# A change to a kernel

A Trainium2 kernel in raw Bass. Each change is traced through the code before it is run; then its result is given, and at the end why.

## The inputs

The reference program's inputs, by name, type and shape:

~~~text
x: float32 [2048, 256]
adj: float32 [2048, 2048]
L0_gnn_Wq: float32 [256, 2048]
L0_gnn_Wk: float32 [256, 2048]
L0_gnn_Wv: float32 [256, 2048]
L0_gnn_Wout: float32 [2048, 256]
L1_gnn_W1: float32 [256, 64]
L1_gnn_W2: float32 [64, 64]
L1_gnn_W3: float32 [256, 64]
L1_gnn_U1: float32 [2, 256, 256]
L1_gnn_U2: float32 [2, 256, 256]
L1_gnn_U3: float32 [2, 256, 256]
L1_gnn_gamma: float32 [256]
L1_gnn_beta: float32 [256]
L2_gnn_W: float32 [256, 256]
L2_gnn_b: float32 [256]
L3_gnn_weight: float32 [256, 256]
~~~

## The kernel

This version passes the check below. Parts that the changes do not touch are left out, as marked.

~~~python
from contextlib import ExitStack
import concourse.bass as bass
from concourse import mybir
F32 = mybir.dt.float32
F16 = mybir.dt.float16
BF16 = mybir.dt.bfloat16
I32 = mybir.dt.int32
U32 = mybir.dt.uint32
ALU = mybir.AluOpType
ACT = mybir.ActivationFunctionType
X = mybir.AxisListType.X
ABSMAX = bass.bass_isa.ReduceOp.absmax
ds = bass.ds
P = 128
N, D, HEADS = 2048, 256, 8
T = N // P
KC = D // P
CH = N // (N // HEADS)
ROWS = N // HEADS
BANK = 512
MASKED = -1.0e6
FAR = -2.0 ** 100
H_SCALE = 16.0
P_SCALE = 32768.0
VW_SCALE = 2.0 ** -7
LN_EPS = 1e-5
LO_GAIN = 2048.0
DEG_SCALE = 0.25
A_SCALE = 64.0
X_SCALE = 1024.0
P_NUC = 0.9
G = 4
CUTS = (5, 7)
FIRST_AT, CLIP = 0.3, 0.1
# ... lines 35 to 41 stand in the diff
    def __call__(self, ins):
        self.note(ins)
        self.wait()
    def wait(self):
        self.engine.wait_ge(self.sem, self.base + self.n)
    def note(self, ins):
        self.n += 1
        ins.then_inc(self.sem, 1)
def nodes(ap):
    return ap.rearrange("(q p c) d -> p c q d", q=2, p=P, c=CH)
def permuted(ap):
    return ap.rearrange("p (r c) -> p c r", c=CH)
def in_order(ap):
    return ap.rearrange("d (q p c) -> d c q p", q=2, p=P, c=CH)
def normalize_stats(nc, eng, chain, x, stats, mv):
    for t in range(T):
        chain.note(nc.vector.bn_stats(stats[:, t, :], x[:, t, :]))
    chain.wait()
    for t in range(T):
        chain.note(nc.vector.bn_aggr(mv[:, t, :], stats[:, t, :]))
    chain.wait()
def build(nc, a, out):
    g = ExitStack()
    def sb(stack, name, shape, dt=F32):
        return stack.enter_context(nc.sbuf_tensor(name, shape, dt))
    def ps(stack, name, shape, dt=F32):
        return stack.enter_context(nc.psum_tensor(name, shape, dt))
    with g:
        def phase(run, *args, **kwargs):
            own = []
            def sem(name):
                own.append(nc.alloc_semaphore(name))
                return own[-1]
# ... lines 75 to 81 stand in the diff
        ident = sb(g, "ident", [P, P])
        am = sb(g, "am", [P, 4])
        winv = sb(g, "winv", [P, 4])
# ... lines 85 to 98 stand in the diff
            w1, w3 = sb(c, "w1", [P, KC, 64]), sb(c, "w3", [P, KC, 2, 64])
            w2 = sb(c, "w2", [64, 2, 64])
            gb = sb(c, "gamma_beta", [P, 2, D])
            Y = sb(c, "y", [P, T, D])
            XA = acc
            phase(prepare, a, deg, scales, ident, ident16, halfp, w1, w2, w3, gb, sc, acc, x_d)
            with ExitStack() as c1:
                Xp = [sb(c1, f"x_{n}", [P, T, D], F16) for n in ("hi", "lo")]
                Xf = [sb(c1, f"xf_{n}", [P, T, D], F16) for n in ("hi", "lo")]
                Xb = [sb(c1, f"xb_{n}", [P, T, D], F16) for n in ("hi", "lo")]
                QT, KT = sb(c1, "logit_q", [P, N]), sb(c1, "logit_k", [P, N])
                for step in range(2):
                    X_ = (Y, XA)[step]
                    phase(refresh, f"qk{step}", acc if step == 0 else XA, X_, ident, halfp, norm=(step == 0),
                          logits=(w1, w2, w3, QT, KT), parts=Xp, rows=X_SCALE)
                    phase(nucleus, f"nuc{step}", QT, KT, Xp, XA, ident,
                          ([a["L1_gnn_U1"][step], a["L1_gnn_U2"][step]] + [a["L1_gnn_U3"][0]] * step, at_d, scales, ident16, Y, sc,
                           Xp, Xf, Xb, step))
                phase(refresh, "u3", XA, XA, ident, halfp, weight=a["L1_gnn_U3"][1], onto=Y)
            phase(normalize_onto, "l1out", Y, halfp, gb, acc, x_d)
        with ExitStack() as c:
# ... lines 120 to 123 left out
            Hq = [sb(c, f"h_{n}", [P, T, D], F16) for n in ("hi", "lo")]
            phase(last_weights, a, ident, wT, bb, scales, l2_in, l3_in, l3_out)
            phase(refresh, "l2h", acc, H, ident, halfp, norm=True, parts=Hq, rows=l2_in[:, :], bias=(acc, bb), lo_gain=LO_GAIN)
            phase(diffuse, "l2d", at_d, ident, None, acc, Hq, DEG_SCALE, scales[:, 2, :], wT, LO_GAIN)
            phase(refresh, "l3h", acc, H, ident, halfp, norm=True, weight=a["L3_gnn_weight"], parts=Hq, rows=l3_in[:, :])
            phase(diffuse, "l3d", at_d, ident, ident16, acc, Hq, 1.0, l3_out[:, :], None, None)
        phase(finish, acc, out)
def setup(nc, sb, ps, sem, a, bias_d, acc, ident, am, winv, sc, halfp, WH, WL, hT_hi, hT_lo):
    w_loaded = [sem(f"{w}_loaded") for w in ("wq", "wk", "wv", "wout")]
    x_loaded, rest_loaded = sem("x_loaded"), sem("rest_loaded")
    dve, pool = sem("setup_dve"), sem("setup_pool")
    extremes, largest, powers, w_hi, stats_done = sem("extremes"), sem("largest"), sem("powers"), sem("w_hi"), sem("stats_done")
    rstd_done, centred, rectified, h_tp, h_hi, h_lo = (sem(s) for s in ("rstd_done", "centred", "rectified", "h_tp", "h_hi", "h_lo"))
    ident_made = sem("ident_made")
    with ExitStack() as c:
# ... lines 139 to 146 left out
        with block:
            @block.sync
            def _(sp):
# ... lines 150 to 152 left out
                sp.dma_start(wo[:, :, :], a["L0_gnn_Wout"].rearrange("(t p) d -> p t d", p=P)).then_inc(w_loaded[3], 16)
# ... lines 154 to 159 left out
            def _(pl):
                nc.gpsimd.memset(ident[:, :], 0.0).then_inc(pool, 1)
# ... lines 162 to 172 left out
            def _(v):
# ... lines 174 to 186 left out
                link.wait()
# ... lines 188 to 190 left out
                nc.vector.reciprocal(winv[:, :], am[:, :]).then_inc(powers, 1)
# ... lines 192 to 198 left out
                for n in range(3):
                    v.wait_ge(w_hi, n + 1)
                    link(nc.vector.scalar_tensor_tensor(out=WL[n][:, :, :], in0=stage[n][:, :, :], scalar=winv[:, n:n + 1],
                                                        in1=WH[n][:, :, :], op0=ALU.mult, op1=ALU.subtract))
                for b in range(2 * T // 4):
                    k, t0 = b % KC, b // KC * BANK
                    v.wait_ge(h_hi, b + 1)
                    nc.vector.tensor_tensor(hT_lo[:, k, t0:t0 + BANK], tp[b % 2][:, :], hT_hi[:, k, t0:t0 + BANK],
                                            ALU.subtract).then_inc(h_lo, 1)
            @block.scalar
            def _(s):
                for t in range(T):
                    s.wait_ge(centred, t + 1)
                    nc.scalar.activation(hx[:, t, :], hx[:, t, :], ACT.Relu, scale=H_SCALE).then_inc(rectified, 1)
                s.wait_ge(powers, 1)
                for n in range(3):
                    nc.scalar.activation(WH[n][:, :, :], stage[n][:, :, :], ACT.Copy, scale=winv[:, n:n + 1]).then_inc(w_hi, 1)
                for b in range(2 * T // 4):
                    k, t0 = b % KC, b // KC * BANK
                    s.wait_ge(h_tp, b + 1)
                    nc.scalar.activation(hT_hi[:, k, t0:t0 + BANK], tp[b % 2][:, :], ACT.Copy).then_inc(h_hi, 1)
            @block.tensor
            def _(pe):
                pe.wait_ge(ident_made, 1)
                pe.wait_ge(rectified, T)
                for b in range(2 * T // 4):
                    k, t0 = b % KC, b // KC * 4
                    if b >= 2:
                        pe.wait_ge(h_lo, b - 1)
# ... lines 228 to 341 stand in the diff
        "exped", "hi", "lo", "hi_turned", "lo_turned", "av_done", "av_free", "chain", "ready"))
    bias_par = [bias_loaded, sem("att_bias_loaded1")]
    BANKS_FREE, VW_FREE, READS_FREE, AV_FREE, PT_FREE, LO_FREE = 4, 2, 4, 2, 2, 1
    PER_HEAD, KQV, PER_VW = 32, 24, 8
    wo_rows = wout.rearrange("(h k p) d -> h p k d", k=KC, p=P)
    with ExitStack() as c:
        VT = [sb(c, f"vT_{n}", [P, KC, N], F16) for n in ("hi", "lo")]
        QT = [sb(c, f"qT_{n}", [P, KC, N], F16) for n in ("hi", "lo")]
        KT = [sb(c, f"kT_{n}", [P, KC, N], F16) for n in ("hi", "lo")]
# ... lines 351 to 362 stand in the diff
        bank = [L[b // 2][:, b % 2 * BANK:(b % 2 + 1) * BANK] for b in range(4)]
        kinds = [(1, KT), (0, QT), (2, VT), None]
        def m0(par): return small[:, par, 0:1]
        def m1(par): return small[:, par, 1:2]
        def nb(par): return small[:, par, 2:3]
        def ssum(par): return small[:, par, 3:4]
        def masked(par): return small[:, par, 4:5]
        def r(par): return small[:, par, 5:6]
        block = nc.Block()
        with block:
            @block.sync
            def _(sp):
                def bias(t, par):
                    sp.dma_start(B[par][:, :], bias_d[ds(t, 1), :, :].rearrange("a p m -> p (a m)")).then_inc(bias_par[par], 16)
# ... lines 377 to 384 left out
                def item(i, after, par):
                    sp.wait_ge(logits_read, 2 * i + 2 + READS_FREE)
                    bias(after, par)
                    turned(i, par)
                def items(h):
                    with sp.Fori(0, T // 2 - 1) as j:
# ... lines 391 to 394 left out
                def weights(h):
                    sp.wait_ge(wo_lo_s, h + 1)
                    sp.dma_start(wo_st[:, :, :], wo_rows[ds(h, 1), :, :, :].rearrange("a p k d -> p (a k) d")).then_inc(wo_loaded, 16)
# ... lines 398 to 407 left out
            def _(pe):
                def project(h, n):
                    kind = kinds[n]
                    with pe.Fori(0, 2) as u:
                        if n == 0:
                            pe.wait_ge(logits_read, 32 * h + READS_FREE)
# ... lines 414 to 416 left out
                        for b in range(4):
                            if kind is None:
# ... lines 419 to 421 left out
                                for m in range(2):
                                    o = VP[b % 2][:, m * D:(m + 1) * D]
                                    for k in range(KC):
                                        for w, x in ((0, 0), (0, 1), (1, 0)):
                                            last = nc.tensor.matmul(o, VT[w][:, k, ds((4 * u + b) * 2 * P + m * P, P)], WO[x][:, k, :],
                                                                    start=(k == 0 and w == x == 0), stop=(k == 1 and w == 1))
                            else:
                                pe.wait_ge(bank_free, KQV * h + 8 * n + 4 * u + b + 1)
                                for m in range(2):
                                    o = bank[b][:, m * ROWS:(m + 1) * ROWS]
                                    for k in range(KC):
                                        for w, x in ((0, 0), (0, 1), (1, 0)):
                                            W = (WH, WL)[w][kind[0]]
                                            hT = (hT_hi, hT_lo)[x]
                                            last = nc.tensor.matmul(o, W[:, k, ds((4 * u + b) * D + m * P, P)], hT[:, k, ds(h * ROWS, ROWS)],
                                                                    start=(k == 0 and w == x == 0), stop=(k == 1 and w == 1))
                            last.then_inc(proj, 1)
                def qk(i, t, first=None):
                    if first is not None:
                        pe.wait_ge(bank_free, KQV * (first + 1) + BANKS_FREE)
                    for half in range(2):
                        pe.wait_ge(logits_read, 2 * i + half + READS_FREE - 1)
                        for b in range(2):
                            o = L[half][:, b * BANK:(b + 1) * BANK]
                            c0 = half * 2 * BANK + b * BANK
                            for k in range(KC):
                                for w, x in ((0, 0), (0, 1), (1, 0)):
                                    last = nc.tensor.matmul(o, QT[w][:, k, ds(t * P, P)], KT[x][:, k, c0:c0 + BANK],
                                                            start=(k == 0 and w == x == 0), stop=(k == 1 and w == 1))
                        last.then_inc(scores, 1)
                def av(i, par, h):
# ... lines 453 to 456 left out
                    for m in range(T):
                        for w, x in ((0, 0), (0, 1), (1, 0)):
                            last = nc.tensor.matmul(AV[par][:, :], PT[par][w][:, m, :], VW[x][:, m, :],
                                                    start=(m == 0 and w == x == 0), stop=(m == T - 1 and w == 1))
                    last.then_inc(av_done, 1)
# ... lines 462 to 490 left out
            def _(s):
                def exp(i, par):
                    s.wait_ge(maxed, i + 1)
                    nc.scalar.activation(masked(par), nb(par), ACT.Exp, bias=minus[:, 0:1], scale=1.0)
                    nc.scalar.activation(E[par][:, :], E[par][:, :], ACT.Exp, bias=nb(par), scale=sc[:, 0:1],
                                         accum_out=ssum(par)).then_inc(exped, 1)
# ... lines 497 to 499 left out
                    nc.scalar.activation(EH[:, :], E[par][:, :], ACT.Copy, scale=P_SCALE).then_inc(hi_s, 1)
                def evacuate(h, n):
                    with s.Fori(0, 2) as u:
                        for b in range(4):
                            s.wait_ge(proj, PER_HEAD * h + 8 * n + 4 * u + b + 1)
                            source, to = batch(n, u, b)
                            nc.scalar.activation(to[0], source, ACT.Copy, scale=VW_SCALE if n == 3 else 1.0).then_inc(proj_hi, 1)
                def begin(h):
                    s.wait_ge(wo_loaded, 16 * (h + 1))
                    nc.scalar.activation(WO[0][:, :, :], wo_st[:, :, :], ACT.Copy, scale=winv[:, 3:4]).then_inc(wo_hi_s, 1)
# ... lines 510 to 514 left out
                def items(h):
                    with s.Fori(0, T // 2 - 1) as j:
# ... lines 517 to 519 left out
                with s.Fori(0, HEADS - 1) as h:
# ... lines 521 to 524 left out
            def _(v):
                nc.vector.memset(minus[:, :], MASKED).then_inc(bank_free, BANKS_FREE)
                nc.vector.memset(small[:, :, :], 0.0).then_inc(wo_lo_s, 1)
                v.wait_ge(wo_lo_s, 1)
                v.wait_ge(bank_free, BANKS_FREE)
                nc.vector.memset(small[:, :, :], 0.0).then_inc(logits_read, READS_FREE)
                v.wait_ge(logits_read, READS_FREE)
                nc.vector.memset(small[:, :, :], 0.0).then_inc(vw_free, VW_FREE)
                v.wait_ge(vw_free, VW_FREE)
                nc.vector.memset(small[:, :, :], 0.0).then_inc(av_free, AV_FREE)
                v.wait_ge(av_free, AV_FREE)
                nc.vector.memset(small[:, :, :], 0.0).then_inc(av_done, PT_FREE)
                v.wait_ge(av_done, PT_FREE)
                nc.vector.memset(small[:, :, :], 0.0).then_inc(lo_s, LO_FREE)
                v.wait_ge(lo_s, LO_FREE)
# ... lines 540 to 558 stand in the diff
                    v.wait_ge(hi_s, i + 1)
                    v.wait_ge(lo_turned, 16 * i + 16)
# ... lines 561 to 567 stand in the diff
                def add(i, t, par, link):
                    link.wait()
                    v.wait_ge(av_done, i + 1 + PT_FREE)
                    nc.vector.scalar_tensor_tensor(out=acc[:, ds(t, 1), :].rearrange("p a d -> p (a d)"), in0=AV[par][:, :], scalar=r(par),
                                                   in1=acc[:, ds(t, 1), :].rearrange("p a d -> p (a d)"),
                                                   op0=ALU.mult, op1=ALU.add).then_inc(av_free, 1)
                def evacuate(h, n):
                    with v.Fori(0, 2) as u:
                        for b in range(4):
                            v.wait_ge(proj_hi, PER_HEAD * h + 8 * n + 4 * u + b + 1)
                            source, to = batch(n, u, b)
                            nc.vector.scalar_tensor_tensor(out=to[1], in0=source, scalar=VW_SCALE if n == 3 else 1.0, in1=to[0],
                                                           op0=ALU.mult, op1=ALU.subtract).then_inc(vw_free if n == 3 else bank_free, 1)
                def weights(h):
                    v.wait_ge(wo_hi_s, h + 1)
                    nc.vector.scalar_tensor_tensor(out=WO[1][:, :, :], in0=wo_st[:, :, :], scalar=winv[:, 3:4], in1=WO[0][:, :, :],
                                                   op0=ALU.mult, op1=ALU.subtract).then_inc(wo_lo_s, 1)
# ... lines 585 to 605 stand in the diff
                    evacuate(h + 1, 0)
                    lo(T * h + T - 1, 1, link)
# ... lines 608 to 618 stand in the diff
                add(T * HEADS - 1, T - 1, 1, link)
def prepare(nc, sb, ps, sem, a, deg, scales, ident, ident16, halfp, w1, w2, w3, gb, sc, acc, x_d):
    loaded, stored, dve, bases, powed, vec_done, spread, ratios, largest = (sem("prep_" + s) for s in (
        "loaded", "stored", "dve", "bases", "powed", "vec", "spread", "ratios", "largest"))
    with ExitStack() as c:
        row = sb(c, "gamma_beta_row", [1, 2 * D])
        ones = sb(c, "ones_row", [1, P])
        base = sb(c, "deg_base", [P, 2, T])
        zero = sb(c, "deg_zero", [P, T])
        ratio, top = sb(c, "deg_ratio", [P, T]), sb(c, "deg_ratio_top", [P, 2])
        bc = ps(c, "gamma_beta_ps", [P, 2 * D])
        block = nc.Block()
        with block:
            @block.sync
            def _(sp):
                sp.dma_start(row[:, 0:D], a["L1_gnn_gamma"].rearrange("(a d) -> a d", a=1)).then_inc(loaded, 16)
                sp.dma_start(row[:, D:2 * D], a["L1_gnn_beta"].rearrange("(a d) -> a d", a=1)).then_inc(loaded, 16)
                sp.dma_start(w1[:, :, :], a["L1_gnn_W1"].rearrange("(k p) n -> p k n", p=P)).then_inc(loaded, 16)
                for n in range(2):
                    sp.dma_start(w3[:, :, n, :], a["L1_gnn_W3"].rearrange("(k p) n -> p k n", p=P)).then_inc(loaded, 16)
                    sp.dma_start(w2[:, n, :], a["L1_gnn_W2"]).then_inc(loaded, 16)
                sp.dma_start(x_d, acc[:, :, :]).then_inc(stored, 16)
                sp.wait_ge(loaded, 16 * 7)
                sp.wait_ge(stored, 16)
            @block.vector
            def _(v):
                link = Chain(v, dve)
                link(nc.vector.memset(ones[:, :], 1.0))
                link(nc.vector.tensor_scalar(ident16[:, :], ident[:, :], A_SCALE, None, ALU.mult))
# ... lines 648 to 651 left out
                nc.vector.tensor_reduce(top[:, 0:1], ratio[:, :], X, ALU.max).then_inc(ratios, 1)
# ... lines 653 to 662 left out
                nc.vector.reciprocal(sc[:, 6:7], sc[:, 7:8]).then_inc(vec_done, 1)
                v.wait_ge(loaded, 16 * 7)
# ... lines 665 to 668 left out
            def _(pl):
                pl.wait_ge(bases, 1)
                for n in range(2):
                    last = nc.gpsimd.tensor_tensor(scales[:, 2 + n, :], base[:, n, :], halfp[:, :], ALU.pow)
                last.then_inc(powed, 1)
# ... lines 674 to 676 left out
            def _(pe):
                pe.wait_ge(loaded, 16 * 7)
                pe.wait_ge(dve, 1)
                nc.tensor.matmul(bc[:, :], ones[:, :], row[:, :], start=True, stop=True).then_inc(spread, 1)
def last_weights(nc, sb, ps, sem, a, ident, wT, bb, scales, l2_in, l3_in, l3_out):
    loaded, turned, copied, one, dve, extreme, largest = (
        sem("lastw_" + s) for s in ("loaded", "turned", "copied", "one", "dve", "extreme", "largest"))
    with ExitStack() as c:
# ... lines 685 to 689 left out
        with block:
            @block.sync
            def _(sp):
                sp.dma_start(w3[:, :, :], a["L3_gnn_weight"].rearrange("(k p) n -> p k n", p=P)).then_inc(loaded, 16)
                sp.dma_start(w0[:, :, :], a["L2_gnn_W"].rearrange("(k p) n -> p k n", p=P)).then_inc(loaded, 16)
                sp.dma_start(row[:, :], a["L2_gnn_b"].rearrange("(a d) -> a d", a=1)).then_inc(loaded, 16)
                sp.wait_ge(loaded, 48)
            @block.tensor
            def _(pe):
                pe.wait_ge(loaded, 48)
# ... lines 700 to 709 left out
            def _(v):
# ... lines 711 to 713 left out
                v.wait_ge(loaded, 48)
# ... lines 715 to 717 left out
                nc.vector.tensor_copy(wT[:, :, :].rearrange("p k d -> p (k d)"), tp[:, :]).then_inc(copied, 1)
                nc.vector.tensor_copy(bb[:, :], bc[:, :]).then_inc(copied, 1)
# ... lines 720 to 725 left out
def normalize_onto(nc, sb, ps, sem, name, src, halfp, gb, add, stored):
    stats_done, rstd_done, dve, scaled, shifted, loaded, summed = (
        sem(f"{name}_{s}") for s in ("stats_done", "rstd_done", "dve", "scaled", "shifted", "loaded", "summed"))
    with ExitStack() as c:
        stats, mv, rstd = sb(c, name + "_stats", [P, T, 6]), sb(c, name + "_mv", [P, T, 2]), sb(c, name + "_rstd", [P, T])
        block = nc.Block()
        with block:
            @block.sync
            def _(sp):
                sp.dma_start(add[:, :, :], stored).then_inc(loaded, 16)
            @block.gpsimd
            def _(pl):
                pl.wait_ge(stats_done, 1)
                nc.gpsimd.tensor_tensor(rstd[:, :], rstd[:, :], halfp[:, :], ALU.pow).then_inc(rstd_done, 1)
                pl.wait_ge(loaded, 16)
# ... lines 741 to 743 left out
            def _(v):
# ... lines 745 to 752 left out
                for t in range(T):
                    v.wait_ge(shifted, t + 1)
                    nc.vector.scalar_tensor_tensor(out=add[:, t, :], in0=src[:, t, :], scalar=rstd[:, t:t + 1], in1=add[:, t, :],
                                                   op0=ALU.mult, op1=ALU.add).then_inc(summed, 1)
def refresh(nc, sb, ps, sem, name, src, dst, ident, halfp, norm=False, weight=None, onto=None, logits=None,
            parts=None, rows=None, bias=None, lo_gain=None):
    (stats_done, rstd_done, dve, centred, ready, tp_s, xt_s, prod_s, u_read, q_s, q_read, w_loaded, scaled, biased, w2_s, w2_read) = (
        sem(f"{name}_{s}") for s in ("stats_done", "rstd_done", "dve", "centred", "ready", "turned", "xT", "product", "u_read",
                                     "qk", "qk_read", "w_loaded", "scaled", "biased", "w2", "w2_read"))
    QUAD = 4
    QUADS = T // QUAD
    turn = weight is not None or logits is not None
    with ExitStack() as c:
# ... lines 766 to 769 left out
        if turn:
            xT = [sb(c, f"{name}_xT{n}", [P, KC, BANK]) for n in range(2)]
            TP = [[ps(c, f"{name}_tp{n}{k}", [P, BANK]) for k in range(KC)] for n in range(2)]
        if weight is not None:
            W = sb(c, name + "_w", [P, KC, D])
            U = [ps(c, f"{name}_u{n}", [P, BANK]) for n in range(2)]
# ... lines 776 to 780 left out
        with block:
            if weight is not None:
                @block.sync
                def _(sp):
                    sp.dma_start(W[:, :, :], weight.rearrange("(k p) d -> p k d", p=P)).then_inc(w_loaded, 16)
# ... lines 786 to 794 left out
            if turn:
                @block.tensor
                def _(pe):
                    def turned(b):
# ... lines 799 to 802 left out
                        for k in range(KC):
                            for m in range(QUAD):
                                last = nc.tensor.transpose(TP[b % 2][k][:, m * P:(m + 1) * P], dst[:, QUAD * b + m, k * P:(k + 1) * P], ident[:, :])
                        last.then_inc(tp_s, 1)
                    def products(b):
                        pe.wait_ge(xt_s, KC * (b + 1))
                        x = xT[b % 2]
                        if weight is not None:
                            if b:
                                pe.wait_ge(u_read, QUAD * b)
                            for m in range(QUAD):
                                for k in range(KC):
                                    last = nc.tensor.matmul(U[m // 2][:, m % 2 * D:(m % 2 + 1) * D], x[:, k, m * P:(m + 1) * P], W[:, k, :],
                                                            start=(k == 0), stop=(k == 1))
                        if logits is not None:
                            if b:
                                pe.wait_ge(q_read, 2 * b)
                            for o, w in ((Q, w1[:, :, :]), (K, w3x)):
                                for k in range(KC):
                                    last = nc.tensor.matmul(o[:, :], w[:, k, :], x[:, k, :], start=(k == 0), stop=(k == 1))
# ... lines 823 to 836 left out
            def _(s):
                for b in range(QUADS + 2):
# ... lines 839 to 848 left out
                    if parts and b >= 2:
                        for t in range(QUAD * (b - 2), QUAD * (b - 1)):
# ... lines 851 to 854 left out
                            nc.scalar.activation(rest[:, t, :], dst[:, t, :], ACT.Copy,
                                                 scale=rows if isinstance(rows, float) else rows[:, t:t + 1]).then_inc(scaled, 1)
# ... lines 857 to 903 left out
def diffuse(nc, sb, ps, sem, name, at_d, ident, ident16, target, parts, scale, rows, weight, lo_gain):
# ... lines 905 to 907 left out
    FREE = 2
    with ExitStack() as c:
        AT = [sb(c, f"{name}_at{n}", [P, 2, T, P], F16) for n in range(2)]
# ... lines 911 to 913 left out
        PR = [ps(c, f"{name}_pr{m}", [P, BANK]) for m in range(2)]
        TP = [ps(c, f"{name}_tp{n}", [P, BANK]) for n in range(2)]
        UP = [ps(c, f"{name}_up{n}", [P, BANK]) for n in range(2)]
        block = nc.Block()
        with block:
# ... lines 919 to 926 left out
            def _(pe):
                def multiply(t, b, half):
# ... lines 929 to 931 left out
                    for o, pairs in enumerate([[(0, 0), (1, 0)] + [(0, 1)] * (1 - low_sum), [(0, 1)] * low_sum]):
                        for m in range(T if pairs else 0):
                            for x, y in pairs:
                                last = nc.tensor.matmul(PR[b][:, o * D:(o + 1) * D], AT[b][:, x, m, :], parts[y][:, m, :],
                                                        start=(m == 0 and (x, y) == pairs[0]),
                                                        stop=(ident16 is None and m == T - 1 and (x, y) == pairs[-1]))
                    if ident16 is not None:
                        for y, part in enumerate(parts):
                            last = nc.tensor.matmul(PR[b][:, 0:D], ident16[:, :], part[:, ds(t, 1), :].rearrange("p a d -> p (a d)"),
                                                    start=False, stop=(y == 1))
                    last.then_inc(prod, 1)
                def weigh(t, b):
# ... lines 944 to 947 left out
                    for k in range(KC):
                        last = nc.tensor.transpose(TP[b][:, k * P:(k + 1) * P], xs[b][:, k * P:(k + 1) * P], ident[:, :])
                    last.then_inc(tp_s, 1)
                    pe.wait_ge(xt_s, t + 1)
                    for k in range(KC):
                        last = nc.tensor.matmul(UP[b][:, 0:D], xT[b][:, k * P:(k + 1) * P], weight[:, k, :], start=(k == 0), stop=(k == 1))
# ... lines 954 to 964 left out
            def _(s):
                def scale_rows(t, b):
                    s.wait_ge(prod, t + 1)
                    s.wait_ge(u_free, t + 1)
                    nc.scalar.activation(xs[b][:, :], PR[b][:, 0:D], ACT.Relu if weight is None else ACT.Copy,
                                         scale=rsc[:, 0, ds(t, 1)]).then_inc(xs_s if lo_gain is None else first_s, 1)
# ... lines 971 to 1017 left out
def nucleus(nc, sb, ps, sem, name, QT, KT, parts, out, ident, diffusion):
    weights, at_d, scales, ident16, y, sc, Xp, Xf, Xb, step = diffusion
# ... lines 1020 to 1029 left out
    RING = (4, 1)[step]
    with ExitStack() as c:
# ... lines 1032 to 1034 left out
        listed, spare = sb(c, name + "_listed", [P, G, 8]), sb(c, name + "_spare", [P, G, 8])
        void = junk[:, 0:N].bitcast(BF16).rearrange("p (a n) -> p a n", a=2)
        PT = [sb(c, f"{name}_pT{n}", [P, T, P], F16) for n in ("hi", "lo")]
# ... lines 1038 to 1040 left out
        small = sb(c, name + "_small", [P, 12, G])
# ... lines 1042 to 1055 left out
        los, his = ([sb(c, f"{name}_{w}{n}", [P, G]) for n in range(2)] for w in ("lo", "hi"))
# ... lines 1057 to 1059 left out
        U = sb(c, name + "_u", [P, FACTORS, KC, D])
# ... lines 1061 to 1063 left out
        L = [ps(c, f"{name}_l{n}", [P, N]) for n in range(2)]
        TP = [L[1][:, n * BANK:(n + 1) * BANK] for n in range(2)]
        SP = L[1][:, 3 * BANK:4 * BANK]
        PR = [L[1][:, 2 * BANK:2 * BANK + D], SP[:, 0:D]]
        DIFFUSED = ((6, 11, 15), (5, 9, 13))[step]
        b_, M, R, tstar, top8, done, x_, y_, z_, Gt, t_, short = (small[:, k, :] for k in range(12))
# ... lines 1070 to 1072 left out
        with block:
# ... lines 1074 to 1083 left out
            def _(pe):
                def diffuse_tile(t):
# ... lines 1086 to 1092 left out
                    for n, (rows, _) in enumerate(jobs):
# ... lines 1094 to 1098 left out
                        for part in rows:
                            last = nc.tensor.matmul(o, ident16[:, :], part[:, t, :], start=False, stop=(part is rows[1]))
                        last.then_inc(s_prod, 1)
                    pe.wait_ge(xs_s, 2 * t + 2)
                    for r in range(2):
                        for k in range(KC):
                            last = nc.tensor.transpose(TP[0][:, r * D + k * P:r * D + (k + 1) * P], xs[:, t % RING, r, k * P:(k + 1) * P], ident[:, :])
# ... lines 1106 to 1311 left out
                def link(ins):
                    v.drain()
                def together(*instructions):
                    v.drain()
                def peak(g, k):
                    i = G * g + k
                    v.wait_ge(scores, i + 1)
                    nc.vector.tensor_reduce(nmax[:, i:i + 1], scores_in(i)[:, :], X, ALU.max, negate=True).then_inc(peaked, 1)
# ... lines 1320 to 1681 left out
    stored = sem("out_stored")
# ... lines 1683 to 1691 left out
def kernel(**inputs):
# ... lines 1693 to 1698 left out
    for name in _INS:
        a = _np.ascontiguousarray(inputs[name])
        arrays[f"in_{name}_dram"] = a
        args[name] = nc.dram_tensor(f"in_{name}_dram", a.shape, _mybir.dt.from_np(a.dtype), kind="ExternalInput").ap()
# ... lines 1703 to 1706 left out
~~~

## The check

Each version is built for the chip and then run in the instruction-level simulator with its race detector on. The run must end, and the outputs must be finite and agree with the reference within bounds. A version can fail by a data race, a semaphore race, a deadlock, NaN or inf, wrong values, a read of memory that it has not written, or a refusal by the build. The simulator fills memory that was never written with NaN and refuses most reads of bytes that still belong to an earlier tile. The race detector takes semaphore waits and drains, with what follows from them, as order. Queue order serves between TensorE's matmuls and transposes, except in the row-tile case below; on another engine it does not order a compute instruction's write after an earlier compute instruction's read, whatever the distance. It also counts as data races, when nothing orders them, two engines on one PSUM bank and 32-partition quadrant, reads included; two matmuls from different row tiles of one tiling mode into one bank and quadrant; and two Pool instructions in which different Q7 cores both read or both write the same 16 partitions, the cores being counted from each operand's start partition. A wait on an engine's compute instruction covers its earlier compute instructions. Most reads of SBUF or PSUM bytes last written under another tensor's name are refused, padding included.

## Change 1, to the kernel above

~~~diff
--- before.py
+++ after.py
@@ -35,7 +35,6 @@
 BELOW_LOW = 0.02
 AIM = 3.0
 TOP_BITS = float(0x3F802000)
-BW = N + 8
 class Chain:
     def __init__(self, engine, sem, base=0):
         self.engine, self.sem, self.base, self.n = engine, sem, base, 0
@@ -75,7 +74,7 @@
             run(nc, sb, ps, sem, *args, **kwargs)
             nc.clear_and_free_semaphores(own)
             nc.all_engine_barrier()
-        bias_d = nc.dram_tensor("bias_scratch", (T, P, BW), F32, kind="Internal").ap()
+        bias_d = nc.dram_tensor("bias_scratch", (T, P, N), F32, kind="Internal").ap()
         at_d = nc.dram_tensor("adjT_scratch", (T, P, 2 * N), F16, kind="Internal").ap()
         x_d = nc.dram_tensor("x_scratch", (P, T, D), F32, kind="Internal").ap()
         acc = sb(g, "acc", [P, T, D])
@@ -85,14 +84,15 @@
         sc = sb(g, "sc", [P, 8])
         halfp = sb(g, "halfp", [P, T])
         deg = sb(g, "deg", [P, 2, T])
+        row_mask = sb(g, "row_mask", [P, 2, T + 1])
         with ExitStack() as c:
             WH = [sb(c, f"w{n}_hi", [P, KC, N], F16) for n in "qkv"]
             WL = [sb(c, f"w{n}_lo", [P, KC, N], F16) for n in "qkv"]
             hT_hi = sb(c, "hT_hi", [P, KC, N], F16)
             hT_lo = sb(c, "hT_lo", [P, KC, N], F16)
             phase(setup, a, bias_d, acc, ident, am, winv, sc, halfp, WH, WL, hT_hi, hT_lo)
-            phase(adjacency, a["adj"], bias_d, at_d, sc, ident, deg)
-            phase(attend, a["L0_gnn_Wout"], bias_d, acc, ident, winv, sc, WH, WL, hT_hi, hT_lo)
+            phase(adjacency, a["adj"], bias_d, at_d, sc, ident, deg, row_mask)
+            phase(attend, a["L0_gnn_Wout"], bias_d, acc, ident, winv, sc, WH, WL, hT_hi, hT_lo, row_mask)
         scales = sb(g, "scales", [P, 4, T])
         ident16 = sb(g, "ident16", [P, P], BF16)
         with ExitStack() as c:
@@ -228,114 +228,117 @@
                     for t in range(4):
                         last = nc.tensor.transpose(tp[b % 2][:, t * P:(t + 1) * P], hx[:, t0 + t, k * P:(k + 1) * P], ident[:, :])
                     last.then_inc(h_tp, 1)
-def adjacency(nc, sb, ps, sem, adj, bias_d, at_d, sc, ident, deg):
-    loaded = [sem(f"adj_loaded{q}") for q in range(2)]
-    (doubled, zeroed, made, dve, tposed, hi_done, lo_done, summed) = (
-        sem("adj_" + s) for s in ("doubled", "zeroed", "made", "dve", "tposed", "hi", "lo", "summed"))
+def adjacency(nc, sb, ps, sem, adj, bias_d, at_d, sc, ident, deg, row_mask):
+    loaded = [sem(f"adj_loaded{u}") for u in range(4)]
+    (copied, zeroed, made, dve, tposed, hi_done, lo_done, summed) = (
+        sem("adj_" + s) for s in ("copied", "zeroed", "made", "dve", "tposed", "hi", "lo", "summed"))
     stored = [sem(f"bias_stored{q}") for q in range(2)]
     at_stored = [sem(f"at_stored{q}") for q in range(2)]
     rows = adj.rearrange("(q p c) m -> c q p m", q=2, p=P, c=CH)
+    AHEAD = 4
+    HALF = N // 2
     with ExitStack() as c:
-        A = [sb(c, f"adj_rows{q}", [P, N]) for q in range(2)]
-        W = [sb(c, f"adj_twice{q}", [P, N]) for q in range(2)]
+        A = [sb(c, f"adj_rows{u}", [P, N]) for u in range(AHEAD)]
+        W = [sb(c, f"adj_permuted{q}", [P, N]) for q in range(2)]
         E = sb(c, "adj_zero", [P, N])
-        masks = sb(c, "adj_masks", [P, 1])
-        B = [sb(c, f"adj_bias{q}", [P, BW]) for q in range(2)]
+        count = sb(c, "adj_count", [P, T])
+        B = [sb(c, f"adj_bias{q}", [P, N]) for q in range(2)]
         AT = [sb(c, f"adjT{q}", [P, 2, T, P], F16) for q in range(2)]
         col = sb(c, "col_parts", [P, T, T])
-        twice = sb(c, "row_twice", [P, T])
-        TP = [ps(c, f"adj_tp{n}", [P, BANK]) for n in range(4)]
+        TP = [ps(c, f"adj_tp{q}", [P, N]) for q in range(2)]
         FREE = 2
         block = nc.Block()
         with block:
             @block.sync
             def _(sp):
-                def store(i, q):
-                    sp.wait_ge(made, 2 * i + q + 1 + FREE)
-                    sp.dma_start(bias_d[ds(2 * i + q, 1), :, :].rearrange("a p m -> p (a m)"), B[q][:, :]).then_inc(stored[q], 16)
-                    sp.wait_ge(lo_done, 8 * i + 4 * q + 4 + 4)
-                    sp.dma_start(at_d[ds(2 * i + q, 1), :, :].rearrange("a p m -> p (a m)"),
+                def store(i, u):
+                    n, q, turn = AHEAD * i + u, u % 2, 2 * i + u // 2
+                    sp.wait_ge(made, n + 1 + FREE)
+                    sp.dma_start(bias_d[ds(n, 1), :, :].rearrange("a p m -> p (a m)"), B[q][:, :]).then_inc(stored[q], 16)
+                    sp.wait_ge(lo_done, 2 * n + 2 + 2 * FREE)
+                    sp.dma_start(at_d[ds(n, 1), :, :].rearrange("a p m -> p (a m)"),
                                  AT[q][:, :, :, :].rearrange("p x m n -> p (x m n)")).then_inc(at_stored[q], 16)
-                for q in range(2):
-                    sp.dma_start(A[q][:, :], rows[0, q, :, :]).then_inc(loaded[q], 16)
-                with sp.Fori(0, CH) as i:
-                    for q in range(2):
-                        store(i, q)
+                for u in range(AHEAD):
+                    sp.dma_start(A[u][:, :], rows[u // 2, u % 2, :, :]).then_inc(loaded[u], 16)
+                with sp.Fori(0, T // AHEAD) as i:
+                    for u in range(AHEAD):
+                        store(i, u)
                 for q in range(2):
                     sp.wait_ge(stored[q], 16 * CH + 16)
                     sp.wait_ge(at_stored[q], 16 * CH + 16)
             @block.tensor
             def _(pe):
-                with pe.Fori(0, CH) as i:
-                    for q in range(2):
-                        pe.wait_ge(loaded[q], 16 * i + 16)
-                        rows_q = permuted(A[q][:, :])
-                        for b in range(4):
-                            pe.wait_ge(lo_done, 8 * i + 4 * q + b + 1)
-                            for m in range(4):
-                                t = 4 * b + m
-                                last = nc.tensor.transpose(TP[b][:, m * P:(m + 1) * P], rows_q[:, t // 2, t % 2 * P:(t % 2 + 1) * P], ident[:, :])
+                with pe.Fori(0, T // AHEAD) as i:
+                    for u in range(AHEAD):
+                        n, q = AHEAD * i + u, u % 2
+                        pe.wait_ge(loaded[u], 16 * i + 16)
+                        rows_u = permuted(A[u][:, :])
+                        for h in range(2):
+                            pe.wait_ge(lo_done, 2 * n + h + 1)
+                            for t in range(T // 2 * h, T // 2 * (h + 1)):
+                                last = nc.tensor.transpose(TP[q][:, t * P:(t + 1) * P], rows_u[:, t // 2, t % 2 * P:(t % 2 + 1) * P], ident[:, :])
                             last.then_inc(tposed, 1)
+            def half(x, h):
+                return x[:, T // 2 * h:T // 2 * (h + 1), :].rearrange("p a b -> p (a b)")
             @block.scalar
             def _(s):
-                def tile(i, q):
-                    s.wait_ge(loaded[q], 16 * i + 16)
-                    s.wait_ge(made, 2 * i + q + 1)
-                    nc.scalar.activation(W[q][:, :], A[q][:, :], ACT.Copy, scale=sc[:, 2:3],
-                                         accum_out=twice[:, ds(2 * i + q, 1)]).then_inc(doubled, 1)
-                    s.wait_ge(at_stored[q], 16 * i + 16)
-                    for b in range(4):
-                        s.wait_ge(tposed, 8 * i + 4 * q + b + 1)
-                        nc.scalar.activation(AT[q][:, 0, 4 * b:4 * b + 4, :].rearrange("p a b -> p (a b)"), TP[b][:, :], ACT.Copy,
+                def tile(i, u):
+                    n, q, turn = AHEAD * i + u, u % 2, 2 * i + u // 2
+                    s.wait_ge(loaded[u], 16 * i + 16)
+                    s.wait_ge(made, n + 1)
+                    nc.scalar.activation(W[q][:, :].rearrange("p (c r) -> p c r", c=CH), permuted(A[u][:, :]), ACT.Copy,
+                                         accum_out=deg[:, 0, ds(n, 1)]).then_inc(copied, 1)
+                    s.wait_ge(at_stored[q], 16 * turn + 16)
+                    for h in range(2):
+                        s.wait_ge(tposed, 2 * n + h + 1)
+                        nc.scalar.activation(half(AT[q][:, 0, :, :], h), TP[q][:, HALF * h:HALF * (h + 1)], ACT.Copy,
                                              scale=A_SCALE).then_inc(hi_done, 1)
-                with s.Fori(0, CH - 1) as i:
-                    for q in range(2):
-                        tile(i, q)
-                        s.wait_ge(doubled, 2 * i + q + 1)
-                        s.wait_ge(zeroed, 2 * i + q + 1)
-                        s.dma_start(A[q][:, :], rows[ds(i + 1, 1), q, :, :].rearrange("a p m -> p (a m)")).then_inc(loaded[q], 16)
-                for q in range(2):
-                    tile(CH - 1, q)
+                with s.Fori(0, T // AHEAD - 1) as i:
+                    for u in range(AHEAD):
+                        tile(i, u)
+                        s.wait_ge(copied, AHEAD * i + u + 1)
+                        s.dma_start(A[u][:, :], rows[ds(2 * i + 2 + u // 2, 1), u % 2, :, :].rearrange("a p m -> p (a m)")).then_inc(loaded[u], 16)
+                for u in range(AHEAD):
+                    tile(T // AHEAD - 1, u)
             @block.vector
             def _(v):
-                for q in range(2):
-                    nc.vector.memset(B[q][:, N:BW], 0.0).then_inc(made, 1)
+                nc.vector.memset(count[:, :], 0.0).then_inc(made, FREE)
                 v.wait_ge(made, FREE)
                 for q in range(2):
-                    nc.vector.memset(B[q][:, N:BW], 0.0).then_inc(stored[q], 16)
+                    nc.vector.memset(count[:, :], 0.0).then_inc(stored[q], 16)
                     v.wait_ge(stored[q], 16)
-                    nc.vector.memset(B[q][:, N:BW], 0.0).then_inc(at_stored[q], 16)
+                    nc.vector.memset(count[:, :], 0.0).then_inc(at_stored[q], 16)
                     v.wait_ge(at_stored[q], 16)
-                nc.vector.memset(B[0][:, N:BW], 0.0).then_inc(lo_done, 4)
-                v.wait_ge(lo_done, 4)
-                with v.Fori(0, CH) as i:
-                    link = Chain(v, dve, i * 16)
-                    for q in range(2):
-                        v.wait_ge(stored[q], 16 * i + 16)
-                        v.wait_ge(loaded[q], 16 * i + 16)
-                        nc.vector.tensor_scalar(E[:, :], A[q][:, :], 0.0, FAR, ALU.is_equal, ALU.mult).then_inc(zeroed, 1)
-                        v.wait_ge(zeroed, 2 * i + q + 1)
-                        v.wait_ge(doubled, 2 * i + q + 1)
-                        link.note(nc.vector.scalar_tensor_tensor(out=B[q][:, 0:N].rearrange("p (c r) -> p c r", c=CH),
-                                                                 in0=permuted(E[:, :]), scalar=0.0, in1=permuted(W[q][:, :]),
-                                                                 op0=ALU.add, op1=ALU.add, accum_out=masks[:, :]))
-                        for b in range(4):
-                            v.wait_ge(hi_done, 8 * i + 4 * q + b + 1)
-                            link.note(nc.vector.tensor_reduce(col[:, 4 * b:4 * b + 4, ds(2 * i + q, 1)].rearrange("p m a -> p (m a)"),
-                                                              TP[b][:, :].rearrange("p (m n) -> p m n", m=4), X, ALU.add))
-                            nc.vector.scalar_tensor_tensor(out=AT[q][:, 1, 4 * b:4 * b + 4, :].rearrange("p a b -> p (a b)"), in0=TP[b][:, :],
-                                                           scalar=A_SCALE, in1=AT[q][:, 0, 4 * b:4 * b + 4, :].rearrange("p a b -> p (a b)"),
+                nc.vector.memset(count[:, :], 0.0).then_inc(lo_done, 2 * FREE)
+                v.wait_ge(lo_done, 2 * FREE)
+                with v.Fori(0, T // AHEAD) as i:
+                    for u in range(AHEAD):
+                        n, q, turn = AHEAD * i + u, u % 2, 2 * i + u // 2
+                        v.wait_ge(copied, n + 1)
+                        v.wait_ge(made, n + FREE)
+                        nc.vector.tensor_scalar(E[:, :], W[q][:, :], 0.0, FAR, ALU.is_equal, ALU.mult).then_inc(zeroed, 1)
+                        v.wait_ge(zeroed, n + 1)
+                        v.wait_ge(stored[q], 16 * turn + 16)
+                        nc.vector.scalar_tensor_tensor(out=B[q][:, :], in0=W[q][:, :], scalar=sc[:, 2:3], in1=E[:, :],
+                                                       op0=ALU.mult, op1=ALU.add, accum_out=count[:, ds(n, 1)]).then_inc(made, 1)
+                        for h in range(2):
+                            v.wait_ge(hi_done, 2 * n + h + 1)
+                            nc.vector.tensor_reduce(col[:, T // 2 * h:T // 2 * (h + 1), ds(n, 1)].rearrange("p m a -> p (m a)"),
+                                                    TP[q][:, HALF * h:HALF * (h + 1)].rearrange("p (m n) -> p m n", n=P), X, ALU.add)
+                            nc.vector.scalar_tensor_tensor(out=half(AT[q][:, 1, :, :], h), in0=TP[q][:, HALF * h:HALF * (h + 1)],
+                                                           scalar=A_SCALE, in1=half(AT[q][:, 0, :, :], h),
                                                            op0=ALU.mult, op1=ALU.subtract).then_inc(lo_done, 1)
-                        link.wait()
-                        link(nc.vector.tensor_scalar(masks[:, :], masks[:, :], 1.0 / FAR, None, ALU.mult))
-                        link(nc.vector.scalar_tensor_tensor(out=B[q][:, N + 1:N + 2], in0=masks[:, :], scalar=0.5, in1=masks[:, :],
-                                                            op0=ALU.is_ge, op1=ALU.mult))
-                        link(nc.vector.tensor_scalar(B[q][:, N:N + 1], B[q][:, N + 1:N + 2], 0.0, FAR, ALU.is_equal, ALU.mult))
-                        nc.vector.tensor_scalar(B[q][:, N:N + 1], B[q][:, N:N + 1], sc[:, 3:4], None, ALU.add).then_inc(made, 1)
-                v.wait_ge(lo_done, 4 * T + 4)
+                link = Chain(v, dve)
+                v.wait_ge(lo_done, 2 * T + 2 * FREE)
                 nc.vector.tensor_reduce(deg[:, 1, :], col[:, :, :], X, ALU.add).then_inc(summed, 1)
-                nc.vector.tensor_scalar(deg[:, 0, :], twice[:, :], sc[:, 0:1], 0.5, ALU.mult, ALU.mult).then_inc(summed, 1)
-def attend(nc, sb, ps, sem, wout, bias_d, acc, ident, winv, sc, WH, WL, hT_hi, hT_lo):
+                v.wait_ge(made, T + FREE)
+                link(nc.vector.tensor_scalar(count[:, :], count[:, :], 1.0 / FAR, None, ALU.mult))
+                link(nc.vector.scalar_tensor_tensor(out=row_mask[:, 1, 0:T], in0=count[:, :], scalar=0.5, in1=count[:, :],
+                                                    op0=ALU.is_ge, op1=ALU.mult))
+                link(nc.vector.tensor_scalar(row_mask[:, 0, 0:T], row_mask[:, 1, 0:T], 0.0, FAR, ALU.is_equal, ALU.mult))
+                link(nc.vector.tensor_scalar(row_mask[:, 0, 0:T], row_mask[:, 0, 0:T], sc[:, 3:4], None, ALU.add))
+                link(nc.vector.tensor_copy(row_mask[:, :, T], row_mask[:, :, 0]))
+def attend(nc, sb, ps, sem, wout, bias_d, acc, ident, winv, sc, WH, WL, hT_hi, hT_lo, row_mask):
     (wo_loaded, wo_hi_s, wo_lo_s, proj, proj_hi, bank_free, vw_free, scores, logits_read, bias_loaded, maxed, exped,
      hi_s, lo_s, hi_turned, lo_turned, av_done, av_free, chain, ready) = (sem("att_" + s) for s in (
         "wo_loaded", "wo_hi", "wo_lo", "proj", "proj_hi", "bank_free", "vw_free", "scores", "logits_read", "bias_loaded", "maxed",
@@ -351,12 +354,12 @@
         VW = [sb(c, f"vw_{n}", [P, T, D], F16) for n in ("hi", "lo")]
         WO = [sb(c, f"wo_{n}", [P, KC, D], F16) for n in ("hi", "lo")]
         wo_st = sb(c, "wo_stage", [P, KC, D])
-        B = [sb(c, f"bias{n}", [P, BW]) for n in range(2)]
+        B = [sb(c, f"bias{n}", [P, N]) for n in range(2)]
         E = [sb(c, f"e{n}", [P, N]) for n in range(2)]
         EH, EL = (sb(c, f"e_{n}", [P, N], F16) for n in ("hi", "lo"))
         PT = [[sb(c, f"pT{q}_{n}", [P, T, P], F16) for n in ("hi", "lo")] for q in range(2)]
         small = sb(c, "att_small", [P, 2, 8])
-        minus = sb(c, "minus", [P, 1])
+        minus, spare = sb(c, "minus", [P, 1]), sb(c, "att_spare", [P, 1])
         L = [ps(c, f"logits{n}", [P, 2 * BANK]) for n in range(2)]
         VP = [ps(c, f"vw_ps{n}", [P, BANK]) for n in range(2)]
         AV = [ps(c, f"av{n}", [P, D]) for n in range(2)]
@@ -540,19 +543,24 @@
                 for turned in (hi_turned, lo_turned):
                     nc.vector.memset(small[:, :, :], 0.0).then_inc(turned, 16)
                     v.wait_ge(turned, 16)
-                def peak(i, par, half, link):
+                def masks(t, par, link):
+                    link.note(nc.vector.tensor_copy(small[:, par, 6:8], row_mask[:, :, ds(t, 1)].rearrange("p x a -> p (x a)")))
+                def peak(i, t, par, half, link):
                     v.wait_ge(scores, 2 * i + half + 1)
                     if half == 0:
                         v.wait_ge(bias_par[par], 8 * (i - par) + 16)
-                    link.note(nc.vector.tensor_copy(small[:, par, 6 + half:7 + half], B[par][:, N + 1 - half:N + 2 - half]))
+                    if half == 0:
+                        link.note(nc.vector.tensor_copy(spare[:, :], minus[:, :]))
+                    else:
+                        masks(t + 1, 1 - par, link)
                     cols = slice(half * 2 * BANK, (half + 1) * 2 * BANK)
                     return nc.vector.tensor_tensor_reduce(
-                        E[par][:, cols], L[half][:, :], B[par][:, cols], 1.0, (B[par][:, N:N + 1], m0(par))[half],
+                        E[par][:, cols], L[half][:, :], B[par][:, cols], 1.0, (small[:, par, 6:7], m0(par))[half],
                         ALU.add, ALU.max, (m0(par), m1(par))[half])
-                def peaks(i, par, link):
-                    peak(i, par, 0, link).then_inc(logits_read, 1)
+                def peaks(i, t, par, link):
+                    peak(i, t, par, 0, link).then_inc(logits_read, 1)
                     v.wait_ge(logits_read, 2 * i + 1 + READS_FREE)
-                    peak(i, par, 1, link).then_inc(logits_read, 1)
+                    peak(i, t, par, 1, link).then_inc(logits_read, 1)
                     v.wait_ge(logits_read, 2 * i + 2 + READS_FREE)
                     nc.vector.tensor_scalar(nb(par), m1(par), sc[:, 1:2], None, ALU.mult).then_inc(maxed, 1)
                 def lo(i, par, link):
@@ -561,7 +569,7 @@
                     nc.vector.scalar_tensor_tensor(out=EL[:, :], in0=E[par][:, :], scalar=P_SCALE, in1=EH[:, :],
                                                    op0=ALU.mult, op1=ALU.subtract).then_inc(lo_s, 1)
                     v.wait_ge(av_free, i - 1 + AV_FREE)
-                    link(nc.vector.scalar_tensor_tensor(out=r(par), in0=masked(par), scalar=small[:, par, 6:7], in1=ssum(par),
+                    link(nc.vector.scalar_tensor_tensor(out=r(par), in0=masked(par), scalar=small[:, par, 7:8], in1=ssum(par),
                                                         op0=ALU.mult, op1=ALU.add))
                     link(nc.vector.reciprocal(r(par), r(par)))
                     link.note(nc.vector.tensor_scalar(r(par), r(par), sc[:, 4:5], None, ALU.mult))
@@ -585,21 +593,23 @@
                 LINKS = 5
                 def items(h):
                     with v.Fori(0, T // 2 - 1) as j:
-                        link = Chain(v, chain, 7 + h * (LINKS * T) + j * (2 * LINKS))
+                        link = Chain(v, chain, 8 + h * (LINKS * T) + j * (2 * LINKS))
                         for par in range(2):
                             i, t = T * h + 2 * j + par, 2 * j + par
                             lo(i + 1, 1 - par, link)
-                            peaks(i + 2, par, link)
+                            peaks(i + 2, t + 2, par, link)
                             add(i, t, par, link)
-                    return Chain(v, chain, 7 + h * (LINKS * T) + (T - 2) * LINKS)
+                    return Chain(v, chain, 8 + h * (LINKS * T) + (T - 2) * LINKS)
                 weights(0)
                 for n in range(3):
                     evacuate(0, n)
                 link = Chain(v, chain)
-                peaks(0, 0, link)
+                masks(0, 0, link)
+                link.wait()
+                peaks(0, 0, 0, link)
                 evacuate(0, 3)
                 lo(0, 0, link)
-                peaks(1, 1, link)
+                peaks(1, 1, 1, link)
                 with v.Fori(0, HEADS - 1) as h:
                     link = items(h)
                     weights(h + 1)
@@ -608,11 +618,11 @@
                     evacuate(h + 1, 1)
                     evacuate(h + 1, 2)
                     add(T * h + T - 2, T - 2, 0, link)
-                    peaks(T * h + T, 0, link)
+                    peaks(T * h + T, 0, 0, link)
                     add(T * h + T - 1, T - 1, 1, link)
                     evacuate(h + 1, 3)
                     lo(T * h + T, 0, link)
-                    peaks(T * h + T + 1, 1, link)
+                    peaks(T * h + T + 1, 1, 1, link)
                 link = items(HEADS - 1)
                 lo(T * HEADS - 1, 1, link)
                 add(T * HEADS - 2, T - 2, 0, link)
~~~

### Trace

1. The diff, in order.
 - `BW` goes and `bias_scratch` shrinks to N columns. `row_mask` [P, 2, 17] is new in the outer scope and is passed to both phases.
 - `adjacency` now has four `A` buffers, and `W` holds a permuted copy made by ScalarE with its row sum in `deg[:, 0]`. `E` comes from `W`, and `count` is [P, T]. Two 4-bank `TP` tensors replace four 1-bank ones, work goes by halves, and the mask arithmetic moves to the end.
 - `attend` has `B` of N columns and a new `spare`. The masks are copied one item ahead into `small[:, ., 6:8]`, `lo` reads index 7, and the chain base goes from 7 to 8.

2. Space. Of the two changed phases attend holds more.
 - Outer: 16384 + 512 + 16 + 16 + 32 + 64 + 128 + 136 = 17288.
 - Weights and hT: 65536.
 - Own: six projections 49152, VW 16384, WO 2048, stage 2048, B 16384, E 16384, EH/EL 8192, PT 16384, small items 72, together 127048.
 - The sum is 209872 bytes against about 212992 usable, which leaves 3120. Adjacency holds about 171 KiB. Its PSUM is 2 × 8 KiB = 16 KiB, exactly eight banks, with no other PSUM tensor visible in that phase. Both fit.

3. Can a refill of `A[u]` overtake a reader? The readers are the ScalarE copy and the transposes; VectorE no longer reads `A`. Before the refill ScalarE has passed `tposed` 2n+1 and 2n+2 and `copied` n+1. For i=0, u=3 (n=3) that is 7, 8 and 4, so both readers are finished. The next source is `rows[2i+2+u//2, u%2]`: at i=2, u=3 it is c=7, q=1, which is tile 15. The last trip has no refill. `loaded[u]` never has two DMAs in flight, because the refill follows the PE's own wait through `tposed`.

4. `W[q]`. ScalarE waits `made` n+1. The count starts at 2 and is k+3 after tile k, so n+1 means that tile n-2 is finished, both reads of `W[q]` included (the tensor_scalar comes earlier on the same engine). Tile 0 asks for 1 and the memset gives 2; tile 15 asks for 16, met by tile 13. VectorE waits `copied` n+1 before reading. This pairing holds.

5. `E` is a single buffer. Does tile n's write meet tile n-1's read? `v.wait_ge(made, n + FREE)` asks n+2, which is exactly tile n-1's STT complete. The read then follows `zeroed` n+1.

6. `B[q]` and `AT[q]`. STT n waits `stored[q]` 16*turn+16. For n=2, turn=1, the value 32 is the 16 seed plus store 0 complete. Store n waits `made` n+3. ScalarE waits `at_stored` with the same count before writing AT half 0; VectorE writes AT half 1 only after `hi_done`, so it inherits that wait. The AT store waits `lo_done` 2n+6 = 4+2(n+1). The final waits of 144 are 16 + 8×16. Seeds are separated by VectorE's own waits, so the four `count` memsets are ordered too, and the first accum write into `count` follows the `lo_done` 4 wait.

7. PSUM banks. Half h of `TP[q]` is columns 1024h to 1024h+1023, banks 2h and 2h+1, with eight transposes, four in each bank. The PE waits `lo_done` 2n+h+1; after tile k, half g the count is 5+2k+g, so that value is tile n-2, half h. At n=2, h=0 it asks 5, met by tile 0 half 0. ScalarE reads after `tposed` 2n+h+1 and VectorE after `hi_done` 2n+h+1. While ScalarE reads half 1, VectorE is on half 0, in other banks. The unmarked tensor_reduce is covered by the STT increment behind it. The reads span two banks; the Trainium skill, in Advanced Engine Details and Errata, says that one instruction may read several PSUM banks.

8. Could the slots wait in a circle? Tile n needs tile n-2 of the consumers and tile n-1 of VectorE itself; sp needs only finished work. Tiles 0 and 1 start on the seeds 2, 16, 16 and 4. No cycle appears.

9. Values. `permuted` gives [P, 8, 256] and matches the `(c r)` view of `W`. Testing `W == 0` equals the old test, since a scale-1 copy keeps zeros. `B` = W*sc2 + E is the old expression in the same column order. `deg[:, 0]` was `twice` times sc0/2; now it is the raw sum. That depends on sc2 being 2/sc0, which is in lines left out, but the raw row sum matches the unscaled column sum in `deg[:, 1]`. The accum output sums the free elements in both layouts. The reduce has m=8, n=128 and fills `col[:, 8h:8h+8, n]`.

10. Mask tail. It waits `made` 18, all 16 tiles. With no zero in a row, `count` is tiny after 1/FAR and gives 0; otherwise it is the number of zeros. Every step is a `link` with a wait. Columns 0 to 15 of both rows are written, then column 16 copies column 0. All 34 elements are defined under `row_mask`, and the phase barrier precedes attend.

11. Index swap. Formerly index 6 held B[N+1], the count. Now index 6 holds row 0 (the initial maximum) and index 7 row 1 (the count). `peak` uses `small[:, par, 6:7]` and `lo` uses `7:8`, each matching its old value.

12. Is a slot overwritten before `lo` reads it? `peaks(k)` at half 1 writes slot 1-par for item k+1, the slot that item k-1 used. The order is `lo(k-1)`, then `peaks(k)`.
 - Start: masks(0,0); peaks(0) writes slot 1 from column 1; lo(0) reads slot 0; peaks(1) writes slot 0 from column 2.
 - Middle, j=3, par=0: lo(7) reads slot 1, then peaks(8) writes slot 1 from column 9.
 - End of head: lo(14) reads slot 0, peaks(15) writes slot 0 from column 16, equal to column 0. lo(15) then reads slot 1 before peaks(16) rewrites it from column 1.
 The read in `lo` is a waited link, so the overwrite is ordered. Column 16 is the largest index and is within 17.

13. Is the ahead copy visible to its reader? It is only noted, but the half 1 reduce follows it on VectorE and `v.wait_ge(logits_read, 2*i+2+READS_FREE)` covers earlier instructions. The first copy has `link.wait()` at 1. `spare` is rewritten only after such waits and is never read; `minus` was set and waited on through `bank_free`. ScalarE touches `nb`, `masked` and `ssum` (2, 4, 3) of a slot, never 6 or 7. The `p x a -> p (x a)` view with a=1 is the shape of the `col` view.

14. Chain counts. Prologue: 1 + 2 + 3 + 2 = 8, the new base. Each item adds 2 + 3 = 5; a head is 14×5 in `items` plus 3+2+3+2 = 10, giving 80 = LINKS×T. The base at h=1 is 88. They agree.

15. Weighing. No open fault remains. The riskiest new access is the ahead write into `small[:, 1-par, 6:8]`, closed by the waited link in `lo` and the `logits_read` wait after each half. Next is the halved PSUM reuse, closed by `lo_done` 2n+h+1. The forecast is that the version passes, the remaining doubt lying with the scale in the lines left out.

Verdict before the run: it passes the check (chance of passing: 88 in 100).

### Result

The version passed the check. It also gave the right result on a Trainium2 chip.

## Why change 1 passed

A near version failed with a data race:

~~~text
RaceCondition: Single-core race (core 0)
WRITE(adj_zero) without proper synchronization with prior op READ(adj_zero) which is DVE instruction #81, but this WRITE is only synchronized with DVE instructions through #80.
[cut]
~~~

From that version to this one:

~~~diff
--- before.py
+++ after.py
@@ -316,4 +316,5 @@
                         n, q, turn = AHEAD * i + u, u % 2, 2 * i + u // 2
                         v.wait_ge(copied, n + 1)
+                        v.wait_ge(made, n + FREE)
                         nc.vector.tensor_scalar(E[:, :], W[q][:, :], 0.0, FAR, ALU.is_equal, ALU.mult).then_inc(zeroed, 1)
                         v.wait_ge(zeroed, n + 1)
~~~

The tightest place is the single buffer `E`, named `adj_zero`. `scalar_tensor_tensor` of tile n-1 reads it and `tensor_scalar` of tile n rewrites it, both on VectorE. The rule is the checker's: outside TensorE, queue order does not order a compute instruction's write after an earlier compute instruction's read. `v.wait_ge(made, n + FREE)` supplies the order. `made` starts at 2 and stands at n+2 once tile n-1's read is complete; for n=1 it asks 3, which only tile 0's increment supplies.

No other wait before the write reaches that read. `copied` n+1 brings in only ScalarE's wait for `made` n+1, which is tile n-2. The `hi_done` waits depend on ScalarE and PE work, which waits for no later VectorE tile than that. `zeroed` covers tile n-1's `tensor_scalar`, not the read behind it.

The near version differs by this line alone. Its message says that a write of `adj_zero` follows a read, DVE #81, while being synchronized only through #80. Likely #81 is the previous tile's `scalar_tensor_tensor` and #80 the `tensor_scalar` waited on through `zeroed`. In the earlier kernel the `link.wait()` after the four-bank loop covered this read.

The printed chip result is for the version with the wait. The near version on a chip: not run.

The trace in hindsight. The forecast was right. Step 5 decided it: the wait asks n+2, reached when tile n-1's read is complete. Step 15 then named another access as riskiest and did not list this one.

Step 2, "about 171 KiB", is false: adjacency adds up to 174024 bytes, about 170 KiB. Attend's 209872 recounts correctly. Step 6, "the four `count` memsets", is false: there are six, one for `made`, four in the loop over q and one for `lo_done`; each is followed by its wait, so its conclusion stands.

Step 9 rested on left-out lines for sc2 being 2/sc0. The pass settles that doubt within the check's bounds.

To carry over. When a change drops a chain wait around a single scratch buffer that one non-TensorE engine rewrites each trip, find the wait before the rewrite that covers the previous trip's last read, and count its semaphore to that exact instruction.
